# A change to a kernel

A Trainium2 kernel in raw Bass. Each change is traced through the code before it is run; then its result is given, and at the end why.

## The inputs

From the reference program:

~~~python
kernel_name = 'mk_pixart_seq_d4_seqx_r8_343de7'
~~~

The reference program's inputs, by name, type and shape:

~~~text
x: float32 [4, 512, 128]
cond_1024: float32 [4, 128]
ctx_1024: float32 [4, 77, 128]
mask_BxS2_ik0: int32 [4, 77]
mask_BxS2_bf1: bool [4, 77]
mask_SxS_bk0: bool [512, 512]
L0_xcond_W_mod: float32 [128, 768]
L0_xcond_b_mod: float32 [768]
L0_xcond_W_qkv: float32 [128, 384]
L0_xcond_b_qkv: float32 [384]
L0_xcond_W_proj: float32 [128, 128]
L0_xcond_b_proj: float32 [128]
L0_xcond_W_qc: float32 [128, 128]
L0_xcond_b_qc: float32 [128]
L0_xcond_W_kvc: float32 [128, 256]
L0_xcond_b_kvc: float32 [256]
L0_xcond_W_cproj: float32 [128, 128]
L0_xcond_b_cproj: float32 [128]
L0_xcond_W_mlp1: float32 [128, 512]
L0_xcond_b_mlp1: float32 [512]
L0_xcond_W_mlp2: float32 [512, 128]
L0_xcond_b_mlp2: float32 [128]
L1_xcond_w_ada: float32 [128, 1152]
L1_xcond_b_ada: float32 [1152]
L1_xcond_w_qkv: float32 [128, 384]
L1_xcond_b_qkv: float32 [384]
L1_xcond_w_so: float32 [128, 128]
L1_xcond_b_so: float32 [128]
L1_xcond_w_q: float32 [128, 128]
L1_xcond_b_q: float32 [128]
L1_xcond_w_kv: float32 [128, 256]
L1_xcond_b_kv: float32 [256]
L1_xcond_w_co: float32 [128, 128]
L1_xcond_b_co: float32 [128]
L1_xcond_w_m1: float32 [128, 1024]
L1_xcond_b_m1: float32 [1024]
L1_xcond_w_m2: float32 [512, 128]
L1_xcond_b_m2: float32 [128]
L2_xcond_ln1_g: float32 [128]
L2_xcond_ln1_b: float32 [128]
L2_xcond_ln3_g: float32 [128]
L2_xcond_ln3_b: float32 [128]
L2_xcond_ln2_g: float32 [128]
L2_xcond_ln2_b: float32 [128]
L2_xcond_sa_wq: float32 [128, 128]
L2_xcond_sa_bq: float32 [128]
L2_xcond_sa_wk: float32 [128, 128]
L2_xcond_sa_bk: float32 [128]
L2_xcond_sa_wv: float32 [128, 128]
L2_xcond_sa_bv: float32 [128]
L2_xcond_sa_wo: float32 [128, 128]
L2_xcond_sa_bo: float32 [128]
L2_xcond_ca_wq: float32 [128, 128]
L2_xcond_ca_bq: float32 [128]
L2_xcond_ca_wk: float32 [128, 128]
L2_xcond_ca_bk: float32 [128]
L2_xcond_ca_wv: float32 [128, 128]
L2_xcond_ca_bv: float32 [128]
L2_xcond_ca_wo: float32 [128, 128]
L2_xcond_ca_bo: float32 [128]
L2_xcond_tp_w: float32 [128, 384]
L2_xcond_tp_b: float32 [384]
L2_xcond_w1: float32 [128, 512]
L2_xcond_b1: float32 [512]
L2_xcond_w2: float32 [512, 128]
L2_xcond_b2: float32 [128]
L3_xcond_adaLN_W: float32 [128, 1152]
L3_xcond_adaLN_b: float32 [1152]
L3_xcond_norm1_w: float32 [128]
L3_xcond_qkv_W: float32 [128, 384]
L3_xcond_attn_out_W: float32 [128, 128]
L3_xcond_normc_w: float32 [128]
L3_xcond_cq_W: float32 [128, 128]
L3_xcond_ck_W: float32 [128, 128]
L3_xcond_cv_W: float32 [128, 128]
L3_xcond_co_W: float32 [128, 128]
L3_xcond_norm2_w: float32 [128]
L3_xcond_mlp_W1: float32 [128, 512]
L3_xcond_mlp_b1: float32 [512]
L3_xcond_mlp_W2: float32 [512, 128]
L3_xcond_mlp_b2: float32 [128]
~~~

## The kernel

This version passes the check below. Parts that the changes do not touch are left out, as marked.

~~~python
from contextlib import ExitStack
import numpy as np
import concourse.bass as bass
from concourse import mybir
F32 = mybir.dt.float32
BF16 = mybir.dt.bfloat16
I32 = mybir.dt.int32
U8 = mybir.dt.uint8
ALU = mybir.AluOpType
ACT = mybir.ActivationFunctionType
AX_X = mybir.AxisListType.X
P = 128
B, N, C = 4, 512, 128
H, HD = 16, 8
LC = 77
HG = 4
G = H // HG
TT = N // P
VW = 32
SCALE = float(HD) ** -0.5
MASKED = -float(2 ** 100)
TAKEN = -3.0e38
SHIFT, WIN, TOPK = 32, 64, 16
LAYERS = 4
FULL = (0, 2, 3)
PAIRS = ((0, 2), (0, 1), (1, 1), (0, 0), (1, 0), (2, 0))
RUNS = ((0, 1, 2), (1, 2, 1), (3, 3, 0))
STACK_M = 73
STACK = 76
EPS = (1e-6, 1e-6, 1e-5, 1e-5)
NMOD = (6, 9, 3, 9)
HID = 512
WIDTHS = [
# ... lines 34 to 38 left out
COLS = [
# ... lines 40 to 44 left out
ROWS = 6
GATE = [(2, None, 5), (2, 5, 8), (0, 1, 2), (2, 5, 8)]
MODS = [((0, 1), None, (3, 4)), ((0, 1), (3, 4), (6, 7)), (None, None, None), ((0, 1), (3, 4), (6, 7))]
def offsets(widths):
    out, at = [], 0
    for layer in widths:
        here = {}
        for name, w in layer.items():
            here[name] = at
            at += w
        out.append(here)
    return out, at
W_AT, W_ALL = offsets(WIDTHS)
C_AT, C_ALL = offsets(COLS)
class Signal:
    def __init__(self, ctx, nc, name, per, start=0, step=1):
        self.sem = ctx.enter_context(nc.semaphore(name))
        self.name, self.per, self.start, self.step = name, per, start, step
    def value(self, layer, b, k):
        fixed = self.start + B * sum(self.per[:layer]) + k
        if isinstance(b, int):
            return self.step * (fixed + b * self.per[layer])
        return b * (self.step * self.per[layer]) + self.step * fixed
def x_steps(layer):
    attention = G * TT + LAG if layer == 1 else 4 * (G * TT + 1)
    rest = 1 + 3 + 3 + (G * TT + LAG) + 3 + 2 + 5
    return 1 + attention, rest
def y_steps(layer):
    return (2, 3) if layer == 1 else (4 + EARLY, 1 + H * TT - EARLY + 1)
def interleave(nx, ny, places):
    order, done = [], 0
    for i in range(nx):
        while done < ny and places(done) <= i:
            order.append("Y")
            done += 1
        order.append("X")
    return order + ["Y"] * (ny - done)
def body_order(x_layer, y_layer):
    xs = x_steps(x_layer) if x_layer is not None else (0, 0)
    ys = y_steps(y_layer) if y_layer is not None else (0, 0)
    if y_layer == 1:
        places = lambda i: (0, 5)[i], lambda i: 2 + 5 * i
    elif x_layer == 1:
        places = lambda i: (0, 4, 6, 8)[i] if i < 4 else 12 + (i - 4) // 4, lambda i: i
    else:
        places = lambda i: (0, 5, 8, 10)[i] if i < 4 else FIRST_A + (i - 4), \
                 lambda i: 1 + i * LATE_A
    return interleave(xs[0], ys[0], places[0]), interleave(xs[1], ys[1], places[1])
def run(eng, x_stream, y_stream, second_prologue):
    def body(x_at, y_at):
        gx = x_stream(*x_at) if x_at else None
        gy = y_stream(*y_at, x_at) if y_at else None
        for phase in body_order(x_at and x_at[0], y_at and y_at[0]):
            for which in phase:
                next(gx if which == "X" else gy)
        for g in (gx, gy):
            assert g is None or next(g, "end") == "end"
    body(None, (0, 0))
    second_prologue()
    for l in range(LAYERS):
        with eng.Fori(0, B - 1) as b:
            body((l, b), (l, b + 1))
        body((l, B - 1), (l + 1, 0) if l + 1 < LAYERS else None)
EARLY = 42
FIRST_A, LATE_A = 31, 0.7
LAG = 3
ACT_LAG = 2
LOADS = 4
def build(nc, a, out):
    ctx = ExitStack()
    with ctx:
        def sb(name, shape, dt=F32):
            return ctx.enter_context(nc.sbuf_tensor(name, shape, dt))
        def sem(name):
            return ctx.enter_context(nc.semaphore(name))
        x = sb("x", [P, B * N])
        w = sb("w", [P, W_ALL])
        cols = sb("cols", [P, C_ALL])
        rows = sb("rows", [P, LAYERS * ROWS * C])
        ident = sb("ident", [P, P])
        identb = sb("identb", [P, P], BF16)
        headmask = sb("headmask", [P, H])
        winbias = sb("winbias", [P, P], BF16)
# ... lines 128 to 149 left out
        kblk = sb("kblk", [P, H * LC])
        vc = sb("vc", [LC, H * VW])
        stat = sb("stat", [P, TT * 6])
        mv = sb("mv", [P, TT * 2])
# ... lines 154 to 164 left out
        split = sb("split", [P, 2 * 3 * N], BF16)
        vs = sb("vs", [P, TT * H * VW])
        qstack = sb("qstack", [P, H * N], BF16)
        kstack = sb("kstack", [P, H * N], BF16)
        mx = sb("mx", [P, TT * H])
        pt = sb("pt", [P, 2 * HG * N])
        e = sb("e", [P, 4 * HG * P])
        top = sb("top", [P, 2 * HG * 8])
# ... lines 173 to 179 left out
        z, hT = on, oT
        rest = gact[:, 2 * N:4 * N]
        rtmp = gact[:, 0:2 * N]
        msplit = split[0:H, 0:3 * N]
# ... lines 184 to 186 left out
        spick = gact[:, 0:2 * HG * LC]
        smask_u = pt[:, :].bitcast(U8)[:, 0:2 * TT * N]
        winb32 = e[:, 0:P]
        ctok = on[0:LC, :]
# ... lines 191 to 193 left out
        pairs = [ctx.enter_context(nc.psum_tensor(f"ps{i}", [P, 2 * N], F32)) for i in range(4)]
        ps = [pairs[i // 2][:, (i % 2) * N:(i % 2 + 1) * N] for i in range(8)]
        qk_dram = nc.dram_tensor("qk_parts", [2, 3, HD, H * N], BF16, kind="Internal").ap()
        m_dram = nc.dram_tensor("m_parts", [H, 3, N], BF16, kind="Internal").ap()
        def signal(name, per, start=0, step=1):
            return Signal(ctx, nc, name, per, start, step)
# ... lines 200 to 204 left out
        abank_full = signal("abank_full", per["a"])
        abank_read = signal("abank_read", per["a"], start=1)
        pv_done = signal("pv_done", per["pv"])
        obank_read = signal("obank_read", [8] * 4, start=1)
        batch_set = signal("batch_set", [1] * 4)
# ... lines 210 to 220 left out
        part_rest = signal("part_rest", per["pr"])
        part_back = signal("part_back", per["pb"])
        qk_split = signal("qk_split", [2 if l in FULL else 0 for l in range(4)])
        parts_out = signal("parts_out", [6 if l in FULL else 0 for l in range(4)], step=16)
# ... lines 225 to 241 left out
        def wcol(l, name, at=0, n=C):
            o = W_AT[l][name] + at
            return w[:, o:o + n]
        def col(l, name, j=0):
            o = C_AT[l][name] + j
            return cols[:, o:o + 1]
        def rowv(l, j, n=1):
            o = (l * ROWS + j) * C
            return rows[:, o:o + n * C]
        def aff(l, i, which, b):
            o = ((l * 3 + i) * 2 + which) * B
            return affine[:, bass.ds(b + o, 1)]
        def heads(ap, n):
            return ap.rearrange("p (h n) -> p h n", n=n)
        nk_of = {"win": P, "cross": LC, "topk": LC}
        def short_kind(l):
            return "topk" if l == 1 else "cross"
        def wait_apart(eng, sig, value):
            if not isinstance(value, int):
                value = eng.to_reg(value)
            eng.wait_ge(loaded, 16 * N_LOADS)
            eng.wait_ge(sig.sem, value)
        block = ctx.enter_context(nc.Block())
        @block.sync
        def _(sp):
# ... lines 267 to 279 left out
            def stacks(l, b, x_at):
# ... lines 281 to 289 left out
                for part in range(LOADS):
                    if x_at:
                        sp.wait_ge(pv_done.sem, pv_done.value(*x_at, ATT_PV[x_at[0]] * (part + 1) // LOADS))
                    c0, c1 = part * H // LOADS * N, (part + 1) * H // LOADS * N
                    for r0, n, kpart in RUNS:
# ... lines 295 to 318 left out
        def _(pe):
            def modulation(l, bank):
                rhs = condT if l == 3 else scondT
                for j in range(NMOD[l]):
                    mm = pe.matmul(bank[:, j * B:(j + 1) * B], wcol(l, "mod", j * C), rhs[:, :], start=True, stop=True)
                return mm
# ... lines 325 to 340 left out
            def y_stream(l, b, x_at):
                d = [0]
                def ybank():
                    pe.wait_ge(ybank_read.sem, ybank_read.value(l, b, max(d[0] - 1, 0)))
                    d[0] += 1
                    return ps[6 + (d[0] - 1) % 2]
                def filled(mm):
                    mm.then_inc(ybank_full.sem, 1)
                def read_y():
                    pe.wait_ge(ybank_read.sem, ybank_read.value(l, b, d[0]))
                def project(name, s_):
                    bank = ybank()
                    filled(pe.matmul(bank[:, :], wcol(l, name, s_ * C), yhT[:, :], start=True, stop=True))
                yield
                bank = ybank()
# ... lines 356 to 366 left out
                def values():
                    bank = ybank()
                    for t in range(TT):
                        mm = pe.matmul(bank[:, t * C:(t + 1) * C], yhT[:, t * P:(t + 1) * P], wcol(l, "qkv", 2 * C),
                                       start=True, stop=True)
                    filled(mm)
                if l == 1:
                    values()
                    yield
                else:
                    for i in range(H * TT):
# ... lines 378 to 385 left out
                        mm = pe.matmul(bank[:, :], qstack[0:STACK_M, h * N + t * P:h * N + (t + 1) * P],
                                       kstack[0:STACK_M, h * N:(h + 1) * N], start=True, stop=l != 3)
                        if l == 3:
                            mm = pe.matmul(bank[:, :], identb[:, :], smask[:, t * N:(t + 1) * N],
                                           start=False, stop=True)
                        filled(mm)
                        yield
# ... lines 393 to 399 left out
            def x_stream(l, b):
                d, na, pv, o = [0], [0], [0], [0]
                def xbank():
                    pe.wait_ge(xbank_read.sem, xbank_read.value(l, b, max(d[0] - 1, 0)))
                    d[0] += 1
                    return ps[2 + (d[0] - 1) % 2]
                def abank():
                    pe.wait_ge(abank_read.sem, abank_read.value(l, b, max(na[0] - 1, 0)))
                    na[0] += 1
                    return (na[0] - 1) % 2
                def obank():
                    pe.wait_ge(obank_read.sem, obank_read.value(l, b, max(o[0] - 1, 0)))
                    o[0] += 1
                    return ps[4 + (o[0] - 1) % 2]
                def filled(mm):
                    mm.then_inc(xbank_full.sem, 1)
                def read_x():
                    pe.wait_ge(xbank_read.sem, xbank_read.value(l, b, d[0]))
                def norm_T(i):
                    yield
                    bank = xbank()
                    for t in range(TT):
                        pe.wait_ge(z_ready.sem, z_ready.value(l, b, 4 * (i - 1) + t + 1))
                        mm = pe.transpose(bank[:, t * P:(t + 1) * P], z[:, t * P:(t + 1) * P], ident[:, :])
                    filled(mm)
                    yield
                    read_x()
                def out_proj(weight):
# ... lines 428 to 438 left out
                        pe.wait_ge(xbank_read.sem, xbank_read.value(l, b, first_d + t + 1))
                        mm = pe.transpose(bank[:, t * P:(t + 1) * P], on[:, t * P:(t + 1) * P], ident[:, :])
                    filled(mm)
                    yield
                    read_x()
                    bank = xbank()
                    for t in range(TT):
                        mm = pe.matmul(bank[:, t * C:(t + 1) * C], oT[:, t * P:(t + 1) * P], weight,
                                       start=True, stop=True)
                    filled(mm)
                    yield
                def short_attention(kind, n_sub):
                    nk = nk_of[kind]
                    queries = qwin if kind == "win" else qT
                    first_a = na[0]
                    for i in range(G * TT + LAG):
                        if i < G * TT:
                            g, t = divmod(i, TT)
                            q = queries[:, t * P:(t + 1) * P]
                            bank = xbank()
                            if kind == "win":
                                pe.wait_ge(kwin_ready.sem, kwin_ready.value(l, b, i + 1))
                                ks = kwin[:, (i % 2) * HG * P:(i % 2 + 1) * HG * P]
                                pe.matmul(bank[:, :], q, ks, start=True, stop=False)
                                mm = pe.matmul(bank[:, :].rearrange("p (h k) -> p h k", h=HG), identb[:, :],
                                               winbias[:, :].unsqueeze(1).broadcast_to([P, HG, P]),
                                               start=False, stop=True)
                            else:
                                masked = l in (2, 3)
                                mm = pe.matmul(bank[:, 0:HG * LC], q, kblk[:, g * HG * LC:(g + 1) * HG * LC],
                                               start=True, stop=not masked)
                                if masked:
                                    mrow = cmrow[:, bass.ds(b * LC + (l - 2) * B * LC, LC)]
                                    mm = pe.matmul(bank[:, 0:HG * LC].rearrange("p (h k) -> p h k", h=HG),
                                                   onesrow[:, :], mrow.unsqueeze(1).broadcast_to([1, HG, LC]),
                                                   start=False, stop=True)
                            filled(mm)
                        j = i - LAG
                        if j >= 0:
                            g, t = divmod(j, TT)
                            bank = ps[abank()]
                            if kind == "topk":
                                pe.wait_ge(sel_ready.sem, sel_ready.value(l, b, j + 1))
                            else:
                                pe.wait_ge(exp_ready.sem, exp_ready.value(l, b, n_sub + j + 1))
                            for h in range(HG):
                                ein = e[:, (j % 4) * HG * P + h * nk:(j % 4) * HG * P + (h + 1) * nk]
                                mm = pe.transpose(bank[0:nk, h * P:(h + 1) * P], ein, ident[:, :])
                            mm.then_inc(abank_full.sem, 1)
                            if t == TT - 1:
                                ob = obank()
                                pe.wait_ge(abank_read.sem, abank_read.value(l, b, first_a + j + 1))
                                pb = (g % 2) * HG * N
                                if kind == "win":
                                    for tt in range(TT):
                                        for h in range(HG):
                                            mm = pe.matmul(
                                                ob[h * VW:(h + 1) * VW, tt * P:(tt + 1) * P],
                                                vs[:, (tt * H + g * HG + h) * VW:(tt * H + g * HG + h + 1) * VW],
                                                pt[:, pb + h * N + tt * P:pb + h * N + (tt + 1) * P],
                                                start=True, stop=True)
                                else:
                                    for h in range(HG):
                                        mm = pe.matmul(ob[h * VW:(h + 1) * VW, :],
                                                       vc[:, (g * HG + h) * VW:(g * HG + h + 1) * VW],
                                                       pt[0:LC, pb + h * N:pb + (h + 1) * N], start=True, stop=True)
                                mm.then_inc(pv_done.sem, 1)
                                pv[0] += 1
                        yield
                if l != 1:
                    pe.wait_ge(mstack_in.sem, mstack_in.value(l, b, 2))
                yield
                if l == 1:
                    yield from short_attention("win", 0)
                else:
                    n_step = G * TT
                    ob = None
                    for i in range(n_step + 1):
                        j = i - 1
                        for half in range(2):
                            if i < n_step:
                                g, kt = divmod(i, TT)
                                pair = 2 * abank()
                                if i == 0 and half == 1:
                                    read_x()
                                for u in range(2):
                                    h = g * HG + 2 * half + u
                                    mm = pe.matmul(ps[pair + u][:, :],
                                                   kstack[0:STACK, h * N + kt * P:h * N + (kt + 1) * P],
                                                   qstack[0:STACK, h * N:(h + 1) * N], start=True, stop=l != 3)
                                    if l == 3:
                                        mm = pe.matmul(ps[pair + u][:, :], identb[:, :],
                                                       smask[:, (TT + kt) * N:(TT + kt + 1) * N],
                                                       start=False, stop=True)
                                mm.then_inc(abank_full.sem, 1)
                            yield
                            if j >= 0 and half == 1:
                                g, kt = divmod(j, TT)
                                if kt == 0:
                                    ob = obank()
                                pe.wait_ge(abank_read.sem, abank_read.value(l, b, 2 * j + 2))
                                for h in range(HG):
                                    hh = g * HG + h
                                    mm = pe.matmul(ob[h * VW:(h + 1) * VW, :],
                                                   vs[:, (kt * H + hh) * VW:(kt * H + hh + 1) * VW],
                                                   pt[:, (j % 2) * HG * N + h * N:(j % 2) * HG * N + (h + 1) * N],
                                                   start=kt == 0, stop=kt == TT - 1)
                                mm.then_inc(pv_done.sem, 1)
                                pv[0] += 1
                            yield
                pe.wait_ge(batch_set.sem, batch_set.value(l, b, 1))
                bank = xbank()
                for i, chunk in enumerate(GATE[l]):
                    if chunk is not None:
                        mm = pe.matmul(bank[:, i * C:(i + 1) * C], condB[:, :], wcol(l, "mod", chunk * C),
                                       start=True, stop=True)
                filled(mm)
                bank = xbank()
                pe.matmul(bank[:, 0:LC], wcol(l, "kvc"), ctxb[:, :], start=True, stop=True)
                filled(pe.matmul(bank[0:LC, P:2 * P], ctxb[:, :], wcol(l, "kvc", C), start=True, stop=True))
                yield
                pe.wait_ge(gated.sem, gated.value(l, b, 1))
                yield from out_proj(wproj[:, :])
                yield from norm_T(1)
                bank = xbank()
                filled(pe.matmul(bank[:, :], wcol(l, "qc"), hT[:, :], start=True, stop=True))
                yield
                read_x()
# ... lines 567 to 570 left out
                yield from norm_T(2)
                first_a = na[0]
                for c in range(4):
                    bank = ps[abank()]
                    pe.matmul(bank[:, :], wcol(l, "m1", c * C), hT[:, :], start=True, stop=True)\
                      .then_inc(abank_full.sem, 1)
                    if l == 1:
                        bank = xbank()
                        filled(pe.matmul(bank[:, :], wcol(l, "m1", HID + c * C), hT[:, :], start=True, stop=True))
                    yield
                if l == 1:
                    read_x()
                else:
                    pe.wait_ge(abank_read.sem, abank_read.value(l, b, first_a + 4))
                pe.wait_ge(gated.sem, gated.value(l, b, 3))
                bank = xbank()
# ... lines 587 to 593 left out
                check_count("a", l, na[0])
                check_count("pv", l, pv[0])
            run(pe, x_stream, y_stream, second_prologue)
        @block.scalar
        def _(act):
            first = W_AT[0]["proj"]
            act.dma_start(w[:, 0:first], a["w"][:, 0:first]).then_inc(loaded_first, 16)
            for l in range(LAYERS):
                lo = W_AT[l]["mod"]
                hi = lo + sum(WIDTHS[l].values())
                lo = max(lo, first)
                act.dma_start(w[:, lo:hi], a["w"][:, lo:hi]).then_inc(loaded_w[l], 16)
            act.wait_ge(loaded_first, 16 * N_FIRST)
            act.activation(scondT[:, :], condT[:, :], ACT.Silu).then_inc(silu_done, 1)
            def second_prologue():
                act.wait_ge(loaded, 16 * N_LOADS)
                act.wait_ge(vstep.sem, NPRO_V)
            act.sem_inc(abank_read.sem, 1)
            act.sem_inc(obank_read.sem, 1)
            act.sem_inc(xbank_read.sem, 1)
            def x_stream(l, b):
                na, pv, o = [0], [0], [0]
                def full():
                    na[0] += 1
                    act.wait_ge(abank_full.sem, abank_full.value(l, b, na[0]))
                    return (na[0] - 1) % 2
                def copy_out(rolled):
                    g = o[0] % G
                    bank = ps[4 + o[0] % 2]
                    o[0] += 1
                    act.wait_ge(pv_done.sem, pv_done.value(l, b, pv[0]))
                    if rolled:
                        act.activation(oe[:, g * N:g * N + SHIFT], bank[:, N - SHIFT:N], ACT.Copy)
                        act.activation(oe[:, g * N + SHIFT:(g + 1) * N], bank[:, 0:N - SHIFT], ACT.Copy)\
                           .then_inc(obank_read.sem, 1)
                    else:
                        act.activation(oe[:, g * N:(g + 1) * N], bank[:, :], ACT.Copy).then_inc(obank_read.sem, 1)
                def short_attention(kind, n_sub):
                    nk = nk_of[kind]
                    for i in range(G * TT + LAG):
                        if i < G * TT:
                            act.wait_ge(xbank_read.sem, xbank_read.value(l, b, FIRST_D[kind][l] + i + 1))
                            ein = e[:, (i % 4) * HG * P:(i % 4) * HG * P + HG * nk]
                            act.activation(ein, ein, ACT.Exp, scale=SCALE).then_inc(exp_ready.sem, 1)
                        j = i - ACT_LAG
                        if 0 <= j < G * TT:
                            g, t = divmod(j, TT)
                            bank = ps[full()]
                            if t == 0 and pv[0] >= 2:
                                act.wait_ge(pv_done.sem, pv_done.value(l, b, pv[0] - 1))
                            pb = (g % 2) * HG * N
                            dst = pt[0:nk, pb:pb + HG * N].rearrange("k (h q) -> k h q", h=HG)[:, :, t * P:(t + 1) * P]
                            act.activation(dst, bank[0:nk, :].rearrange("k (h q) -> k h q", h=HG), ACT.Copy)\
                               .then_inc(abank_read.sem, 1)
                            if t == TT - 1:
                                pv[0] += 1
                                copy_out(kind == "win")
                        yield
                yield
                if l == 1:
                    yield from short_attention("win", 0)
                else:
                    for i in range(G * TT + 1):
                        if 2 <= i < G * TT:
                            act.wait_ge(pv_done.sem, pv_done.value(l, b, i - 1))
                        for half in range(2):
                            if i < G * TT:
                                pair = full()
                                o_p = (i % 2) * HG * N + half * 2 * N
                                act.activation(pt[:, o_p:o_p + 2 * N], pairs[pair][:, :], ACT.Exp, scale=SCALE)\
                                   .then_inc(abank_read.sem, 1)
                            yield
                            if half == 1 and i > 0 and i % TT == 0:
                                pv[0] = i
                                copy_out(False)
                            yield
                for _ in range(7):
# ... lines 671 to 674 left out
                for c in range(4):
                    bank = ps[full()]
                    act.activation(gact[:, c * N:(c + 1) * N], bank[:, :], MLP_ACT[l],
                                   bias=col(l, "m1", c)).then_inc(abank_read.sem, 1)
                    yield
                yield
            def y_stream(l, b, x_at):
                for _ in range(sum(y_steps(l))):
                    yield
            run(act, x_stream, y_stream, second_prologue)
        @block.gpsimd
        def _(pool):
            pool.memset(neghalf[:, :], -0.5).then_inc(pool_step.sem, 1)
            pool.wait_ge(pool_step.sem, 1)
            def second_prologue():
                pool.wait_ge(loaded, 16 * N_LOADS)
                pool.wait_ge(vstep.sem, CTX_VAR)
                pool.tensor_scalar(veps[0:LC, :], mv[0:LC, 1:2 * B:2], EPS[0], None, ALU.add).then_inc(pool_step.sem, 1)
                pool.wait_ge(pool_step.sem, 2)
                pool.tensor_tensor(rstd[0:LC, :], veps[0:LC, :], neghalf[0:LC, :], ALU.pow).then_inc(ctx_rstd, 1)
                for l in range(LAYERS):
                    pool.wait_ge(loaded_w[l], 16)
            def y_stream(l, b, x_at):
# ... lines 698 to 704 left out
                for s_ in range(2):
                    if l != 1:
                        sp3 = [split[:, (s_ * 3 + i) * N:(s_ * 3 + i + 1) * N] for i in range(3)]
                        r_s = rest[:, s_ * N:(s_ + 1) * N]
                        if l == 3:
                            pool.wait_ge(ybank_read.sem, ybank_read.value(l, b, 3 + 2 * s_))
# ... lines 711 to 721 left out
                for _ in range(sum(y_steps(l)) - 4):
                    yield
                check_count("pb", l, npb[0])
                check_count("pr", l, npr[0])
            def x_stream(l, b):
                def inverse_root(i):
                    wait_apart(pool, var_ready, var_ready.value(l, b, i))
                    pool.tensor_scalar(veps[:, :], mv[:, 1:2 * TT:2], EPS[l], None, ALU.add).then_inc(pool_step.sem, 1)
                    pool.wait_ge(pool_step.sem, pool_step.value(l, b, i))
                    pool.tensor_tensor(rstd[:, :], veps[:, :], neghalf[:, :], ALU.pow).then_inc(rstd_ready.sem, 1)
                def add_bias(i):
                    pool.wait_ge(gated.sem, gated.value(l, b, i + 1))
                    if i == 0:
                        wait_apart(pool, yz_ready, yz_ready.value(l, b, 4))
                    else:
                        wait_apart(pool, z_ready, z_ready.value(l, b, 4 * i))
                    xs = x[:, bass.ds(b * N, N)].rearrange("p (t c) -> p t c", t=TT)
                    pool.tensor_tensor(xs, xs, bias3[:, i * C:(i + 1) * C].unsqueeze(1).broadcast_to([P, TT, C]),
                                       ALU.add).then_inc(xbias.sem, 1)
                yield
                if l == 1:
                    for i in range(G * TT + LAG):
                        if i < G * TT:
                            g, t = divmod(i, TT)
                            if i >= 2:
                                pool.wait_ge(xbank_full.sem, xbank_full.value(l, b, FIRST_D["win"][1] + i - 1))
                            ks = kwin[:, (i % 2) * HG * P:(i % 2 + 1) * HG * P]
                            pool.tensor_tensor(ks.rearrange("p (h k) -> p h k", h=HG),
                                               kT[:, t * P:(t + 1) * P].unsqueeze(1).broadcast_to([P, HG, P]),
                                               headmask[:, g * HG:(g + 1) * HG].unsqueeze(2).broadcast_to([P, HG, P]),
                                               ALU.mult).then_inc(kwin_ready.sem, 1)
                        yield
                else:
                    for _ in range(4 * (G * TT + 1)):
                        yield
                first_d = 16 if l == 1 else 0
                wait_apart(pool, xbank_read, xbank_read.value(l, b, first_d + 1))
# ... lines 759 to 773 left out
                        last = pool.tensor_tensor(bias3[:, i * C:(i + 1) * C], rowv(l, i), g3, ALU.mult)
                    last.then_inc(gated.sem, 1)
                    if i == 0:
                        add_bias(0)
                        pool.wait_ge(xbank_read.sem, xbank_read.value(l, b, first_d + 2))
                        pool.tensor_tensor(kblk[:, :].rearrange("p (h k) -> p h k", h=H),
                                           kcT[:, :].unsqueeze(1).broadcast_to([P, H, LC]),
                                           headmask[:, :].unsqueeze(2).broadcast_to([P, H, LC]), ALU.mult)\
                            .then_inc(kblk_ready.sem, 1)
                yield
                for _ in range(3):
                    yield
                inverse_root(1)
                add_bias(1)
                yield
                for _ in range(2 + G * TT + LAG + 3):
                    yield
                inverse_root(2)
                add_bias(2)
                yield
                for _ in range(1 + 5):
                    yield
            run(pool, x_stream, y_stream, second_prologue)
        @block.vector
        def _(dve):
            n = [0]
            def pstep(ins):
                n[0] += 1
                ins.then_inc(vstep.sem, 1)
                dve.wait_ge(vstep.sem, n[0])
            dve.memset(ones16[:, :], 1.0)
# ... lines 805 to 808 left out
            dve.memset(kstack[64:96, :], 1.0)
            dve.memset(vs[:, :], 0.0)
            dve.memset(vc[:, :], 0.0)
            pstep(dve.memset(modc[:, :], 0.0))
            dve.memset(vs[:, :].rearrange("p (h n) -> p h n", n=VW)[:, :, HD], 1.0)
            dve.memset(affine[:, :], 0.0)
            def norms(l, bank=None, full=None, read=None):
# ... lines 816 to 872 left out
            def xtile(b, t, nt=1):
                return x[:, bass.ds(b * N + t * C, nt * C)]
            def affine_T(l, b, i, bank, dst):
                sc, sh = aff(l, i, 0, b), aff(l, i, 1, b)
                if l == 1 and i == 0:
                    dve.tensor_scalar(dst[:, N - SHIFT:N], bank[:, 0:SHIFT], sc, sh, ALU.mult, ALU.add)
                    return dve.tensor_scalar(dst[:, 0:N - SHIFT], bank[:, SHIFT:N], sc, sh, ALU.mult, ALU.add)
                return dve.tensor_scalar(dst[:, :], bank[:, :], sc, sh, ALU.mult, ALU.add)
            def y_stream(l, b, x_at):
                d, nv, npr, npb = [0], [0], [0], [0]
                def step(ins, separate=False):
                    nv[0] += 1
                    ins.then_inc(yvstep.sem, 1)
                    if separate:
                        wait_apart(dve, yvstep, yvstep.value(l, b, nv[0]))
                    else:
                        dve.wait_ge(yvstep.sem, yvstep.value(l, b, nv[0]))
                def full():
                    d[0] += 1
                    dve.wait_ge(ybank_full.sem, ybank_full.value(l, b, d[0]))
                    return ps[6 + (d[0] - 1) % 2]
                def done(ins):
                    ins.then_inc(ybank_read.sem, 1)
# ... lines 896 to 911 left out
                for s_ in range(2):
                    if l == 1:
                        bank = full()
                        if x_at and x_at[0] == 1:
                            dve.wait_ge(pv_done.sem, pv_done.value(*x_at, ATT_PV[1]))
                        done(dve.tensor_scalar((qwin, kT)[s_][:, :], bank[:, :], col(l, "qkv", s_), None, ALU.add))
                        yield
                        continue
                    sp3 = [split[:, (s_ * 3 + i) * N:(s_ * 3 + i + 1) * N] for i in range(3)]
                    r_s = rest[:, s_ * N:(s_ + 1) * N]
                    if l == 3:
                        qf = (qT, kT)[s_][:, :]
# ... lines 924 to 943 left out
                def values():
                    bank = full()
                    if x_at:
                        dve.wait_ge(pv_done.sem, pv_done.value(*x_at, ATT_PV[x_at[0]]))
                    done(dve.tensor_copy(vs[:, :].rearrange("p (t h n) -> p t h n", t=TT, n=VW)[:, :, :, 0:HD],
                                         bank[:, :].rearrange("p (t h n) -> p t h n", t=TT, n=HD)))
                if l == 1:
# ... lines 951 to 973 left out
            def x_stream(l, b):
                d, nv = [0], [0]
                def step(ins, separate=False):
                    nv[0] += 1
                    ins.then_inc(vstep.sem, 1)
                    if separate:
                        wait_apart(dve, vstep, vstep.value(l, b, nv[0]))
                    else:
                        dve.wait_ge(vstep.sem, vstep.value(l, b, nv[0]))
                def full():
                    d[0] += 1
                    dve.wait_ge(xbank_full.sem, xbank_full.value(l, b, d[0]))
                    return ps[2 + (d[0] - 1) % 2]
                def done(ins):
                    ins.then_inc(xbank_read.sem, 1)
                def norm_T(i):
                    for t in range(TT):
                        ins = dve.bn_stats(stat[:, t * 6:(t + 1) * 6], xtile(b, t))
                    step(ins, True)
                    for t in range(TT):
                        ins = dve.bn_aggr(mv[:, 2 * t:2 * t + 2], stat[:, t * 6:(t + 1) * 6])
# ... lines 995 to 1003 left out
                def out_proj(i, vbias):
                    for t in range(TT):
                        bank = full()
                        o4 = bank[:, :].rearrange("p (h n) -> p h n", n=VW)
                        rd = rden[:, t * H:(t + 1) * H]
                        step(dve.reciprocal(rd, o4[:, :, HD]))
# ... lines 1010 to 1013 left out
                    if vbias is None:
                        done(dve.tensor_copy(oT[:, :], bank[:, :]))
                    else:
                        done(dve.tensor_scalar(oT[:, :], bank[:, :], vbias, None, ALU.add))
                    yield
                    residual(i)
                    yield
                def residual(i):
                    bank = full()
                    dve.wait_ge(xbias.sem, xbias.value(l, b, i + 1))
                    done(dve.tensor_tensor(xtile(b, 0, TT), bank[:, :], xtile(b, 0, TT), ALU.add))
                    wait_apart(dve, xbank_read, xbank_read.value(l, b, d[0]))
                def short_attention(kind, n_sub, first_a):
                    nk = nk_of[kind]
                    assert d[0] == FIRST_D[kind][l], (kind, l, d[0])
                    for i in range(G * TT + LAG):
                        if i < G * TT:
                            bank = full()
                            s4 = bank[:, 0:HG * nk].rearrange("p (h k) -> p h k", h=HG)
                            e4 = e[:, (i % 4) * HG * P:(i % 4) * HG * P + HG * nk].rearrange("p (h k) -> p h k", h=HG)
                            if kind == "topk":
                                sr = srow[:, (i % 2) * HG * LC:(i % 2 + 1) * HG * LC]
                                sp_ = spick[:, (i % 2) * HG * LC:(i % 2 + 1) * HG * LC]
                                tp = top[:, (i % 2) * HG * 8:(i % 2 + 1) * HG * 8]
                                step(dve.tensor_copy(sr, bank[:, 0:HG * LC]), True)
                                for rnd in range(TOPK // 8):
                                    src = sr if rnd == 0 else sp_
                                    best = tp if rnd == 0 else top2[:, :]
                                    for h in range(HG):
                                        ins = dve.max(best[:, h * 8:(h + 1) * 8], src[:, h * LC:(h + 1) * LC])
                                    step(ins, True)
                                    for h in range(HG):
                                        ins = dve.match_replace(sp_[:, h * LC:(h + 1) * LC], best[:, h * 8:(h + 1) * 8],
                                                                src[:, h * LC:(h + 1) * LC], TAKEN)
                                    step(ins, True)
                                m4 = tp[:, 0:HG * 8:8]
                            else:
                                m4 = mxs[:, (i % 4) * HG:(i % 4 + 1) * HG]
                                step(dve.tensor_reduce(m4, s4, AX_X, ALU.max))
                            if i >= 4:
                                dve.wait_ge(abank_full.sem, abank_full.value(l, b, first_a + i - 3))
                            done(dve.tensor_tensor(e4, s4, m4.unsqueeze(2).broadcast_to([P, HG, nk]), ALU.subtract))
                        j = i - 1
                        if kind == "topk" and 0 <= j < G * TT:
                            dve.wait_ge(exp_ready.sem, exp_ready.value(l, b, n_sub + j + 1))
                            ej = e[:, (j % 4) * HG * P:(j % 4) * HG * P + HG * nk]
                            dve.scalar_tensor_tensor(out=ej, in0=spick[:, (j % 2) * HG * LC:(j % 2 + 1) * HG * LC],
                                                     scalar=TAKEN, in1=ej, op0=ALU.is_le, op1=ALU.mult)\
                               .then_inc(sel_ready.sem, 1)
                        yield
                yield
                if l == 1:
                    yield from short_attention("win", 0, 0)
                    first_a = 16
                else:
                    for _ in range(4 * (G * TT + 1)):
                        yield
                    first_a = 32
                src = condT if l == 3 else scondT
                dve.tensor_copy(condB[:, :], src[:, bass.ds(b, 1)].broadcast_to([P, P]))
# ... lines 1074 to 1084 left out
                else:
                    dve.tensor_scalar(kcT[:, :], bank[:, 0:LC], col(l, "kvc", 0), None, ALU.add)
                v3 = vc[:, :].rearrange("p (h n) -> p h n", n=VW)
                src = bank[0:LC, P:2 * P].rearrange("p (h n) -> p h n", n=HD)
                if l == 2:
# ... lines 1090 to 1103 left out
                yield
                yield from short_attention(short_kind(l), 16 if l == 1 else 0, first_a)
                first_a += 16
                yield from out_proj(1, None if l == 3 else col(l, "kvc", 1))
                yield from norm_T(2)
                for c in range(4):
                    if l == 1:
                        bank = full()
                        dve.wait_ge(abank_read.sem, abank_read.value(l, b, first_a + c + 1))
                        gc = gact[:, c * N:(c + 1) * N]
                        done(dve.scalar_tensor_tensor(out=gc, in0=bank[:, :], scalar=col(l, "m1", 4 + c), in1=gc,
# ... lines 1115 to 1121 left out
MLP_ACT = [ACT.Gelu_apprx_tanh, ACT.Silu, ACT.Gelu, ACT.Gelu_apprx_tanh]
N_FIRST = 5
N_LOADS = 12
NPRO_D = 1
CTX_VAR = 6
CTX_NORM = 7
NPRO_V = 18
PER = {
    "yd": [69, 4, 69, 71],
    "xd": [34, 54, 34, 34],
    "a": [52, 36, 52, 52],
    "pv": [20, 8, 20, 20],
    "pr": [2, 0, 2, 4],
    "pb": [0, 0, 0, 4],
    "sub": [16, 32, 16, 16],
    "v": [26, 106, 26, 26],
    "yv": [5, 1, 5, 3],
}
ATT_PV = [16, 4, 16, 16]
FIRST_D = {"win": {1: 0}, "topk": {1: 26}, "cross": {0: 10, 2: 10, 3: 10}}
def check_count(name, layer, n):
    if PER[name][layer] != n: print("COUNT", name, layer, n, PER[name][layer], flush=True)
NAMES = [
# ... lines 1145 to 1151 left out
COL_NAMES = [
# ... lines 1153 to 1158 left out
ROW_NAMES = [("b_proj", "b_cproj", "b_mlp2"), ("b_so", "b_co", "b_m2"), ("sa_bo", "ca_bo", "b2"), (None, None, "mlp_b2")]
GATE_ROWS = ["b_mod", "b_ada", "tp_b", "adaLN_b"]
def lay_out(inputs):
    def get(l, names):
        names = (names,) if isinstance(names, str) else names
        return [np.asarray(inputs[f"L{l}_xcond_{n}"]) for n in names]
# ... lines 1165 to 1187 left out
    cos = np.tile(np.cos(emb).T, (H, 2)).astype(np.float32)
    sin = np.tile((np.sin(emb) * sign).T, (H, 2)).astype(np.float32)
    win = np.arange(P) // WIN
# ... lines 1191 to 1212 left out
def kernel(**inputs):
# ... lines 1214 to 1217 left out
    for name, v in lay_out(inputs).items():
        v = np.ascontiguousarray(v)
        arrays[f"in_{name}"] = v
        args[name] = nc.dram_tensor(f"in_{name}", v.shape, mybir.dt.from_np(v.dtype), kind="ExternalInput").ap()
    out = nc.dram_tensor("out_x", (P, B * N), F32, kind="ExternalOutput").ap()
# ... lines 1223 to 1227 left out
~~~

## The check

Each version is built for the chip and then run in the instruction-level simulator with its race detector on. The run must end, and the outputs must be finite and agree with the reference within bounds. A version can fail by a data race, a semaphore race, a deadlock, NaN or inf, wrong values, a read of memory that it has not written, or a refusal by the build. The simulator fills memory that was never written with NaN and refuses most reads of bytes that still belong to an earlier tile. The race detector takes semaphore waits and drains, with what follows from them, as order. Queue order serves between TensorE's matmuls and transposes, except in the row-tile case below; on another engine it does not order a compute instruction's write after an earlier compute instruction's read, whatever the distance. It also counts as data races, when nothing orders them, two engines on one PSUM bank and 32-partition quadrant, reads included; two matmuls from different row tiles of one tiling mode into one bank and quadrant; and two Pool instructions in which different Q7 cores both read or both write the same 16 partitions, the cores being counted from each operand's start partition. A wait on an engine's compute instruction covers its earlier compute instructions. Most reads of SBUF or PSUM bytes last written under another tensor's name are refused, padding included.

## Change 1, to the kernel above

~~~diff
--- before.py
+++ after.py
@@ -66,8 +66,8 @@
             return self.step * (fixed + b * self.per[layer])
         return b * (self.step * self.per[layer]) + self.step * fixed
 def x_steps(layer):
-    attention = G * TT + LAG if layer == 1 else 4 * (G * TT + 1)
-    rest = 1 + 3 + 3 + (G * TT + LAG) + 3 + 2 + 5
+    attention = G * TT + TAIL + 1 if layer == 1 else 4 * (G * TT + 1)
+    rest = 1 + 3 + 3 + (G * TT + TAIL + 1) + 3 + 2 + 5
     return 1 + attention, rest
 def y_steps(layer):
     return (2, 3) if layer == 1 else (4 + EARLY, 1 + H * TT - EARLY + 1)
@@ -109,6 +109,7 @@
 FIRST_A, LATE_A = 31, 0.7
 LAG = 3
 ACT_LAG = 2
+TAIL = LAG + 1
 LOADS = 4
 def build(nc, a, out):
     ctx = ExitStack()
@@ -451,7 +452,7 @@
                     nk = nk_of[kind]
                     queries = qwin if kind == "win" else qT
                     first_a = na[0]
-                    for i in range(G * TT + LAG):
+                    for i in range(G * TT + TAIL + 1):
                         if i < G * TT:
                             g, t = divmod(i, TT)
                             q = queries[:, t * P:(t + 1) * P]
@@ -474,7 +475,7 @@
                                                    start=False, stop=True)
                             filled(mm)
                         j = i - LAG
-                        if j >= 0:
+                        if 0 <= j < G * TT:
                             g, t = divmod(j, TT)
                             bank = ps[abank()]
                             if kind == "topk":
@@ -485,25 +486,27 @@
                                 ein = e[:, (j % 4) * HG * P + h * nk:(j % 4) * HG * P + (h + 1) * nk]
                                 mm = pe.transpose(bank[0:nk, h * P:(h + 1) * P], ein, ident[:, :])
                             mm.then_inc(abank_full.sem, 1)
-                            if t == TT - 1:
-                                ob = obank()
-                                pe.wait_ge(abank_read.sem, abank_read.value(l, b, first_a + j + 1))
-                                pb = (g % 2) * HG * N
-                                if kind == "win":
-                                    for tt in range(TT):
-                                        for h in range(HG):
-                                            mm = pe.matmul(
-                                                ob[h * VW:(h + 1) * VW, tt * P:(tt + 1) * P],
-                                                vs[:, (tt * H + g * HG + h) * VW:(tt * H + g * HG + h + 1) * VW],
-                                                pt[:, pb + h * N + tt * P:pb + h * N + (tt + 1) * P],
-                                                start=True, stop=True)
-                                else:
+                        j = i - TAIL
+                        if j >= 0 and j % TT == TT - 1:
+                            g = j // TT
+                            ob = obank()
+                            pe.wait_ge(abank_read.sem, abank_read.value(l, b, first_a + j + 1))
+                            pb = (g % 2) * HG * N
+                            if kind == "win":
+                                for tt in range(TT):
                                     for h in range(HG):
-                                        mm = pe.matmul(ob[h * VW:(h + 1) * VW, :],
-                                                       vc[:, (g * HG + h) * VW:(g * HG + h + 1) * VW],
-                                                       pt[0:LC, pb + h * N:pb + (h + 1) * N], start=True, stop=True)
-                                mm.then_inc(pv_done.sem, 1)
-                                pv[0] += 1
+                                        mm = pe.matmul(
+                                            ob[h * VW:(h + 1) * VW, tt * P:(tt + 1) * P],
+                                            vs[:, (tt * H + g * HG + h) * VW:(tt * H + g * HG + h + 1) * VW],
+                                            pt[:, pb + h * N + tt * P:pb + h * N + (tt + 1) * P],
+                                            start=True, stop=True)
+                            else:
+                                for h in range(HG):
+                                    mm = pe.matmul(ob[h * VW:(h + 1) * VW, :],
+                                                   vc[:, (g * HG + h) * VW:(g * HG + h + 1) * VW],
+                                                   pt[0:LC, pb + h * N:pb + (h + 1) * N], start=True, stop=True)
+                            mm.then_inc(pv_done.sem, 1)
+                            pv[0] += 1
                         yield
                 if l != 1:
                     pe.wait_ge(mstack_in.sem, mstack_in.value(l, b, 2))
@@ -630,7 +633,8 @@
                         act.activation(oe[:, g * N:(g + 1) * N], bank[:, :], ACT.Copy).then_inc(obank_read.sem, 1)
                 def short_attention(kind, n_sub):
                     nk = nk_of[kind]
-                    for i in range(G * TT + LAG):
+                    first_pv = pv[0]
+                    for i in range(G * TT + TAIL + 1):
                         if i < G * TT:
                             act.wait_ge(xbank_read.sem, xbank_read.value(l, b, FIRST_D[kind][l] + i + 1))
                             ein = e[:, (i % 4) * HG * P:(i % 4) * HG * P + HG * nk]
@@ -639,15 +643,16 @@
                         if 0 <= j < G * TT:
                             g, t = divmod(j, TT)
                             bank = ps[full()]
-                            if t == 0 and pv[0] >= 2:
-                                act.wait_ge(pv_done.sem, pv_done.value(l, b, pv[0] - 1))
+                            if t == 0 and g >= 2:
+                                act.wait_ge(pv_done.sem, pv_done.value(l, b, first_pv + g - 1))
                             pb = (g % 2) * HG * N
                             dst = pt[0:nk, pb:pb + HG * N].rearrange("k (h q) -> k h q", h=HG)[:, :, t * P:(t + 1) * P]
                             act.activation(dst, bank[0:nk, :].rearrange("k (h q) -> k h q", h=HG), ACT.Copy)\
                                .then_inc(abank_read.sem, 1)
-                            if t == TT - 1:
-                                pv[0] += 1
-                                copy_out(kind == "win")
+                        j = i - TAIL
+                        if j >= 0 and j % TT == TT - 1:
+                            pv[0] += 1
+                            copy_out(kind == "win")
                         yield
                 yield
                 if l == 1:
@@ -740,7 +745,7 @@
                                        ALU.add).then_inc(xbias.sem, 1)
                 yield
                 if l == 1:
-                    for i in range(G * TT + LAG):
+                    for i in range(G * TT + TAIL + 1):
                         if i < G * TT:
                             g, t = divmod(i, TT)
                             if i >= 2:
@@ -786,7 +791,7 @@
                 inverse_root(1)
                 add_bias(1)
                 yield
-                for _ in range(2 + G * TT + LAG + 3):
+                for _ in range(2 + G * TT + TAIL + 1 + 3):
                     yield
                 inverse_root(2)
                 add_bias(2)
@@ -1026,7 +1031,7 @@
                 def short_attention(kind, n_sub, first_a):
                     nk = nk_of[kind]
                     assert d[0] == FIRST_D[kind][l], (kind, l, d[0])
-                    for i in range(G * TT + LAG):
+                    for i in range(G * TT + TAIL + 1):
                         if i < G * TT:
                             bank = full()
                             s4 = bank[:, 0:HG * nk].rearrange("p (h k) -> p h k", h=HG)
~~~

### Trace

**Step 1. Hunks in order.**
- `x_steps`: short attention goes from `G * TT + LAG` to `G * TT + TAIL + 1` steps, in both phases.
- `TAIL = LAG + 1` = 4 is defined at module level.
- TensorE `short_attention`: loop length; guard `0 <= j < G * TT` on the transposes (ps0/ps1, `abank_full`).
- TensorE: the PV matmuls (`ob` in ps4/ps5, reads of `pt`, `vs`, `vc`, increment of `pv_done`) move to `j = i - TAIL`.
- ScalarE: `first_pv` saved; the `pt` reuse wait becomes `g >= 2` with `first_pv + g - 1`; `copy_out` (`oe`, ps4/ps5, `obank_read`) moves to `i - TAIL`.
- Pool: two loop lengths.
- VectorE `short_attention`: loop length.

**Step 2. Step counts.** G = H // HG = 4, TT = 4, so G*TT = 16 and the loop has 21 trips instead of 19. Attention for layer 1 is 1+21 = 22 steps, and `rest` = 1+3+3+21+3+2+5 = 38. Pool attention for layer 1: one yield and 21. Pool rest: 1, then 3, then 1 after `add_bias(1)`, then 2+16+4+1+3 = 26, then 1, then 6, which sums to 38. ScalarE: 7 + 21 + 4 + 1 = 33 are visible and the remaining 5 fall in left-out lines 671-674, whose 3+2 is not tied to the changed length in anything printed. TensorE and VectorE call the function itself, which yields 21 times. `run` asserts equality, and the counts fit.

**Step 3. TensorE indices.** Transposes: i = 3..18 gives j = 0..15; i = 19 and 20 are stopped by `j < G * TT`. PV: j = i-4 takes 3, 7, 11, 15 at i = 7, 11, 15, 19. At i = 20, j = 16 and 16 % 4 = 0, so nothing runs. Per call, 16 A banks and 4 PVs, so PER "a" and "pv" stay as they were. `g = j // TT` gives 0..3, and scores take their own `g` from `divmod(i, TT)` first. Operands of the PV are unchanged.

**Step 4. Does PV read complete `pt`?** Group 0 at i = 7 waits `first_a + j + 1` = first_a + 4, which is the evacuation of tile 3. In the meantime transposes of tile 4 were issued at i = 7 into another A bank, guarded by `abank()`. ScalarE may already be writing tiles 4 and 5 of group 1, but those go to `pb` = half 1, while PV 0 reads half 0. The data is complete and disjoint.

**Step 5. Can group g overwrite `pt` before PV g-2 has read it?** Tile 8 (g = 2, t = 0) waits `first_pv + 1`, the PV of group 0; tile 12 waits `first_pv + 2`, the PV of group 1. Since `pv[0]` now rises later (at ScalarE step 7 rather than 5), the old form would count differently, but the new one uses g. At ScalarE step 10 the local `pv[0]` is first_pv+1, yet the wait does not use it. This closes for g = 2 and 3.

**Step 6. The dropped waits for g = 0 and 1 in a second attention.** In layers 0, 2, 3 `first_pv` is 16: before, tile 0 waited for 15 and tile 4 for 16. Now neither waits. The last full-attention `copy_out(False)` at i = 16 set `pv[0] = i` = 16 and waited `pv_done.value(l, b, 16)` on this same engine. In layer 1, the win pass ended with `copy_out` at pv = 4, which waited for 4. Across batches the last `copy_out` waited for 20 or 8. So each PV that read either half has been waited for before the engine reaches the new write. The removed waits were redundant.

**Step 7. Output banks.** PV number o waits `obank_read.value(..., o-1)`; with `start=1` this means copies 0..o-2 are done. For o = 2 that is copy 0, and bank 4 is free; for o = 3 copy 1 frees bank 5. `copy_out` picks `ps[4 + o[0] % 2]` in the same sequence and waits `pv[0]`, which was raised immediately before: 1..4 for win, 5..8 for topk, 17..20 for cross. TensorE writes one bank while ScalarE reads the other, so no bank conflict arises.

**Step 8. Is there a cycle between TensorE and ScalarE?** ScalarE step 7: exp 7, evacuates tile 5, then copies group 0. Tile 5 needs TensorE step 8, which lies after PV 0 (step 7). TensorE step 8 needs `xbank_read` of score 6, exp of tile 5, and evacuation of tile 3 (ScalarE step 5): all before ScalarE's step 7 evacuation. TensorE step 15 (PV 2) needs copy 0, ScalarE step 7: done. TensorE step 19 needs evacuation 15 at ScalarE step 17, which needs TensorE step 18. ScalarE step 19 waits for PV 3 from TensorE step 19. No loop closes. Step 11 is the same pattern, one group on.

**Step 9. `e` slots.** VectorE writes slot i % 4 after `abank_full` of first_a + i - 3, i.e. transposes of tile i-4. Transposes stay at LAG = 3, and for TensorE step i-1 nothing new blocks except PV, whose waits were followed above. Topk: selection j at VectorE step j+1 precedes transposes at step j+3. Unchanged.

**Step 10. Y work that waits for the later PV.** With x layer 1 and y layer 2, SP loads part p after `pv_done` = p+1. PV q is now at attention step 4q+3, order index 4q+4: 8, 12, 16, 20. Scores sit at place 12 + (i-4)//4. With four tiles per head, heads 0, 4, 8 come before X indices 12, 16, 20, and need PV 1, 2, 3 at 8, 12, 16. Slack is four indices. TensorE's wait for the stacks is in left-out lines. Could it ask one part ahead? The full-attention order shows otherwise: head 0 at index 31 follows PV 4 at index 20, while PV 8 is at 36, so a one-part-ahead wait could not have worked there. The 42 early scores reach head 10 only, so PV 4 is not needed in that phase by parts.

**Step 11. Other Y waits.** VectorE's `qwin`/`kT` and `vs` writes wait for `ATT_PV` = 4, now issued at index 20 of the 22-step attention phase. For layer 1 only two Y steps lie in that phase (places 0, 5); the positions of the printed waits pass through omitted lines, but waiting there would have blocked on the old index 19 too. The write-after-read protection is by count, so a later PV is still covered.

**Step 12. `oe` and consumers.** `copy_out` still increments `obank_read` four times per attention, in the same order, before out_proj. The wait in out_proj is left out; by count it is unaffected. Writing `oe` still follows a `pv_done` wait, which covers TensorE's earlier reads. All increments on `pv_done` come from TensorE and all attention increments on `obank_read` from ScalarE, so no new mixing of increments arises.

**Step 13. Weighing.** No fault was found. The riskiest access is ScalarE's write of `pt` halves for g = 0 and 1 in the second attention without a reuse wait. The line closing it is `act.wait_ge(pv_done.sem, pv_done.value(l, b, pv[0]))` in the preceding `copy_out`. Remaining doubt lies in the omitted stack waits. The forecast is a pass.

Verdict before the run: it passes the check (chance of passing: 92 in 100).

### Result

The version passed the check.

## Why change 1 passed

A near version deadlocked:

~~~text
DeadlockException: Deadlock detected!
simulate(): machine quiescent with 16 timeline(s) still parked — deadlock:
  Core 0: PE waits for ACT, ACT waits for PE.
  The program has branches, so an instruction said to be still to come may never run.
  Core 0: PE is stuck at I-1556 (Matmult, kernel.py:487): exp_ready (Sem131) is 16 and must be >= 17. ACT I-7553 (Activation, kernel.py:641) adds 1 on each pass of its loop, and ACT is stuck in that loop at I-7695; 159 more instructions would add to it.
  Core 0: ACT is stuck at I-7695 (Activation, kernel.py:633): pv_done (Sem106) is 19 and must be >= 20. PE I-716 (Matmult, kernel.py:545) adds 1 on each pass of its 
~~~

From that version to this one:

~~~diff
--- before.py
+++ after.py
@@ -476,5 +476,5 @@
                             filled(mm)
                         j = i - LAG
-                        if j >= 0:
+                        if 0 <= j < G * TT:
                             g, t = divmod(j, TT)
                             bank = ps[abank()]
~~~

The delicate place is TensorE's guard `if 0 <= j < G * TT:` on the transposes. The loop now runs 21 trips, and `j = i - LAG` reaches 16 at i = 19 and 17 at i = 20, though only 16 tiles exist. The last PV, moved to `j = i - TAIL`, also sits at i = 19, after the transposes in program order.

The near version kept `if j >= 0:`. At i = 19 it would wait for `exp_ready` of tile 16. The message shows exactly this: `exp_ready` "is 16 and must be >= 17" at a Matmult. ScalarE does 16 exponentials per cross attention, so the next comes only after it passes `copy_out`. There it is stuck with `pv_done` "is 19 and must be >= 20". Sixteen full-attention PVs plus three make 19, and the twentieth lies behind TensorE's wait. The numbers fit the first batch of layer 0. The code decides this: each engine meets its waits in program order, and here each one waits for an increment behind the other's wait.

With the upper bound, TensorE skips tiles 16 and 17 and issues PV 20. The `pt` reuse also holds: `first_pv + g - 1` covers g = 2 and 3, and for g = 0 and 1 the preceding `copy_out` has already waited for the PVs that read both halves.

On a chip. No chip run of this version is shown, and a pass in the simulator leaves that open.

The trace in hindsight. The forecast was right. Step 3 decided it: "i = 19 and 20 are stopped by `j < G * TT`"; steps 5 to 8 close `pt` reuse, output banks and the wait order.

Step 2 is false in "33 are visible": of ScalarE's 38 rest steps only the last 4 + 1 = 5 have printed yields. The body of `range(7)` and the second attention's call lie in left-out lines.

Step 4 is false in "tiles 4 and 5": tile 5 is transposed at TensorE step 8, behind PV 0, so only tile 4 can be evacuated beside that PV.

Steps 2, 10, 11 and 12 rested partly on left-out lines. The pass settles, for the simulator, the yield counts and the doubt about the stack waits.

To carry over. When a software-pipelined loop is lengthened to delay one stage, check that every other stage has an upper bound on its own index, and look for a wait on a nonexistent tile placed before the delayed stage's last work.
